# A change to a kernel

A Trainium2 kernel in raw Bass. Each change is traced through the code before it is run; then its result is given, and at the end why.

## The inputs

From the reference program:

~~~python
kernel_name = 'mk_perceiver_d1_seqx_r8_b7f3fa'
~~~

The reference program's inputs, by name, type and shape:

~~~text
x: float32 [16, 64, 128]
ctx_1024: float32 [16, 1601, 128]
L0_xattn_Wq: float32 [128, 128]
L0_xattn_bq: float32 [128]
L0_xattn_Wk: float32 [128, 128]
L0_xattn_bk: float32 [128]
L0_xattn_Wv: float32 [128, 128]
L0_xattn_bv: float32 [128]
L0_xattn_Wo: float32 [128, 128]
L0_xattn_bo: float32 [128]
L0_attn_ln1_w: float32 [128]
L0_attn_ln1_b: float32 [128]
L0_attn_ln2_w: float32 [128]
L0_attn_ln2_b: float32 [128]
L0_attn_in_proj_w: float32 [644, 128]
L0_attn_conv_w: float32 [384, 4]
L0_attn_conv_b: float32 [384]
L0_attn_dt_bias: float32 [4]
L0_attn_A_log: float32 [4]
L0_attn_D_param: float32 [4]
L0_attn_norm_w: float32 [256]
L0_attn_out_proj_w: float32 [128, 256]
L0_attn_fc_w: float32 [512, 128]
L0_attn_fc_b: float32 [512]
L0_attn_proj_w: float32 [128, 512]
L0_attn_proj_b: float32 [128]
L0_ffn_centroid: float32 [8, 128]
L0_ffn_Wg: float32 [8, 128, 342]
L0_ffn_bg: float32 [8, 342]
L0_ffn_W1: float32 [8, 128, 342]
L0_ffn_b1: float32 [8, 342]
L0_ffn_W2: float32 [8, 342, 128]
L0_ffn_b2: float32 [8, 128]
~~~

## The kernel

This version passes the check below. Parts that the changes do not touch are left out, as marked.

~~~python
from contextlib import ExitStack
import concourse.bass as bass
from concourse import mybir
ALU = mybir.AluOpType
ACT = mybir.ActivationFunctionType
AX = mybir.AxisListType
F32 = mybir.dt.float32
BF16 = mybir.dt.bfloat16
P = 128
B, LQ, LK = 16, 64, 1601
H, HD = 16, 8
T = B * LQ
NT = T // P
EPS = 1e-5
G = 4
# ... lines 16 to 21 left out
LKP = NK * P
LKS = 1632
VW, VH = GH * HD + 2, GH - 1
NPROB, NSCORE, NSLOT, NQ = 4, 3, 3, 4
PREFETCH = 3
# ... lines 27 to 33 stand in the diff
V_CW, V_CB, V_D, V_NW, V_FCB = 9, 21, 24, 26, 28
V_BQL = 32
NV = 36
R_BV, R_BO, R_PB, R_ALOG, R_DTB = 0, 128, 256, 384, 388
NR = 392
MH = 4
E, NH, HT = 8, 3, 114
# ... lines 41 to 43 left out
def units_at(i, k):
    found = []
    for b in (i + 1, i + 2):
        lead = {1: 0, 2: 3}.get(b, LEAD)
        found += [(b, u) for u in range(16) if 1 <= b < B and
                  NK * (b - 1) - lead + (lead + 8) * u // 16 == NK * i + k]
    return found
def keys_at(i, k):
    steps = K_STEPS if i else (9, 11)
    return [(i + PREFETCH, steps.index(k))] if k in steps and i + PREFETCH < B else []
def turn_step(i):
    return 9 if i else 10
def tail_at(i, k):
    at = NK * (i - B + 2) + k - TAIL
# ... lines 58 to 60 left out
TOKENS = (0, P, 512, T)
# ... lines 62 to 68 left out
def ring_order():
    order = [("k", 0, 0), ("k", 0, 1), ("x", 0, 0), ("q", 0, 0)]
    order += [("m", 0, u) for u in range(16)] + [("t", 0, 0), ("v", 2, 0), ("v", 2, 1)]
    for i in range(B):
        for k in range(NK):
            order += [("m",) + unit for unit in units_at(i, k)[:1]]
            if k in V_STEPS and 0 < i < B - 2:
# ... lines 76 to 78 left out
            if k == turn_step(i) and i + 1 < B:
# ... lines 80 to 82 left out
RING = {what: n for n, what in enumerate(ring_order())}
# ... lines 84 to 91 left out
def attention(nc, A, keep):
    with ExitStack() as ctx:
        def sb(name, shape, dt=F32):
            return ctx.enter_context(nc.sbuf_tensor(name, shape, dt))
# ... lines 96 to 210 left out
        def _(sp):
# ... lines 212 to 216 left out
            def load_later():
                for to, of in ((keep.iota, A["iota"]), (keep.wo, A["wo"]), (keep.win, A["win"]),
                               (keep.wout, A["wout"]), (keep.wfc, A["wfc"]), (keep.wproj, A["wproj"])):
                    sp.dma_start(to[:], of).then_inc(s_later, 16)
                sp.dma_start(keep.rows[:], A["rows"].to_broadcast([P, NR])).then_inc(s_later, 16)
            sp.wait_ge(s_init, 6)
            for half in HALVES:
                sp.dma_start(k_stack[half + TERM:half + TERM + 2, :, :, :], ones_in[:, :]).then_inc(s_ones, 16)
# ... lines 225 to 237 stand in the diff
                n, done = b % NSLOT, s_stack[b % NSLOT]
                if b >= NSLOT:
                    sp.wait_ge(s_score, 2 * NK * (b - NSLOT + 1))
                if b == 0:
# ... lines 242 to 244 left out
                for t in range(2):
                    if t:
                        at_step(i, H_STEP)
# ... lines 248 to 250 left out
                at_step(i, L_STEP)
# ... lines 252 to 264 left out
            def load_experts(i, k, m, r):
                if m < 2:
                    sp.wait_ge(s_split, B - 1)
                else:
                    sp.wait_ge(s_expert, 2 * (m - 1))
                at_step(i, k)
                rows = slice(32 * r, 32 * r + 32)
                sp.dma_start(ctx_in[rows, m % 2, 0:4 * NH * HT],
                             A["wgu"][rows, 2 * m:2 * m + 2].rearrange("p e g c -> p (e g c)")).then_inc(
                    s_stage[m % 2], 16)
            for i in range(-2, B):
                if i + 2 < B:
                    stack(i, i + 2)
                if i == -2:
                    load(i, 2)
                if i == -1:
                    load(i, 3)
# ... lines 282 to 288 stand in the diff
                    for r in range(4):
                        load_experts(i, 4 + r, 0, r)
                    load_experts(i, 8, 1, 0)
                if i == B - 3:
                    for r in range(4):
                        load_experts(i, 4 + r, 2, r)
# ... lines 295 to 300 stand in the diff
                if i == B - 3:
                    for r in range(1, 4):
                        load_experts(i, 9 + r, 3, r)
            sp.wait_ge(s_later, 7 * 16)
        @block.gpsimd
        def _(pool):
# ... lines 307 to 309 left out
            pool.tensor_tensor(wkv_hi[:], wkv[:], one[:].unsqueeze(2).to_broadcast([P, 2, P]),
                               ALU.mult).then_inc(s_wsplit, 1)
            pool.wait_ge(s_wsplit, 1)
            pool.tensor_tensor(wkv_lo[:], wkv[:], wkv_hi[:], ALU.subtract).then_inc(s_wsplit, 1)
            def split(b):
# ... lines 315 to 321 left out
                else:
                    made = [RING["v", b - 2, 1]] + ([RING["k", b - 2, 1]] if b > 4 else [])
                    if b == 4:
                        spare_made(pool, ("k", 2, 3))
                    pool.wait_ge(s_wide, 1 + max(made))
                pool.tensor_tensor(ctx_hi[:, n, 0:LK], ctx_in[:, n, :], one[:].to_broadcast([P, LK]),
                                   ALU.mult).then_inc(s_splithi, 1)
                pool.wait_ge(s_splithi, b)
                pool.tensor_tensor(ctx_lo[:, n, 0:LK], ctx_in[:, n, :], ctx_hi[:, n, 0:LK],
                                   ALU.subtract).then_inc(s_split, 1)
            def split_keys(b):
# ... lines 333 to 337 left out
                pool.tensor_tensor(k_hi[:, 0:LK], k_full[:, 0:LK], one[:].to_broadcast([P, LK]),
                                   ALU.mult).then_inc(s_khi, 1)
                pool.wait_ge(s_khi, b)
                pool.tensor_tensor(k_lo[:, 0:LK], k_full[:, 0:LK], k_hi[:, 0:LK], ALU.subtract).then_inc(s_klo, 1)
            def lay_queries(b):
# ... lines 343 to 348 left out
                for r in range(2):
                    pool.tensor_scalar(q_cur[:, b % NQ, :, r, :], q_terms[:, :, LQ * b:LQ * b + LQ],
                                       keep.marks[:, r:r + 1], None, ALU.mult).then_inc(s_qcur, 1)
            def low_queries(what):
                _, part, g = what
                toks = slice(TOKENS[part], TOKENS[part + 1])
                spare_emptied(pool, what)
                pool.tensor_tensor(q_terms[:, g, toks], q_full[:, g, toks], q_terms[:, g, toks],
                                   ALU.subtract).then_inc(s_qlow, 1)
# ... lines 358 to 370 left out
            for i in range(B):
                if i + 4 < B:
                    split(i + 4)
                if i + PREFETCH < B:
                    split_keys(i + PREFETCH)
                    lay_queries(i + PREFETCH)
            def split_experts(m):
                pool.wait_ge(s_stage[m % 2], 64 * (m // 2 + 1))
                got = ctx_in[:, m % 2, 0:4 * NH * HT]
                hi = keep.w_hi[:, 2 * m:2 * m + 2].rearrange("p e g c -> p (e g c)")
                lo = keep.w_lo[:, 2 * m:2 * m + 2].rearrange("p e g c -> p (e g c)")
                pool.tensor_tensor(hi, got, one[:].to_broadcast([P, 4 * NH * HT]), ALU.mult).then_inc(s_expert, 1)
                pool.wait_ge(s_expert, 2 * m + 1)
                pool.tensor_tensor(lo, got, hi, ALU.subtract).then_inc(s_expert, 1)
# ... lines 385 to 388 left out
            pool.tensor_tensor(keep.x[:], keep.x[:], keep.rows[:, R_BO:R_BO + P].unsqueeze(1).to_broadcast(
                [P, NT, P]), ALU.add).then_inc(s_xbias, 1)
            pool.tensor_tensor(keep.delta[:], keep.ident[:, 0:LQ].unsqueeze(1).to_broadcast([P, 8, LQ]),
                               keep.ident[:, LQ:P].unsqueeze(1).to_broadcast([P, 8, LQ]), ALU.add).then_inc(s_laid, 1)
            for c in range(2):
                pool.tensor_scalar(keep.skip[:, c, :], keep.ident[:], keep.vecs[:, V_D + c:V_D + c + 1], None,
                                   ALU.mult).then_inc(s_laid, 1)
            for c in range(2):
                pool.tensor_scalar(keep.wout[:, c, :], keep.wout[:, c, :], keep.vecs[:, V_NW + c:V_NW + c + 1], None,
                                   ALU.mult).then_inc(s_laid, 1)
            pool.wait_ge(s_selin, 16)
            pool.tensor_copy(keep.sel[:].rearrange("k h c -> k (h c)"), sel_in).then_inc(s_laid, 1)
# ... lines 401 to 404 left out
        def _(pe):
# ... lines 406 to 413 left out
            def turned_tokens(out, part):
                first = TOKENS[part]
# ... lines 416 to 467 left out
            def maxima(b, u):
                g, part = u // 4, u % 4
# ... lines 470 to 596 left out
        def _(act):
            for to, of in ((keep.vecs, A["vecs"]), (keep.marks, A["marks"])):
                act.dma_start(to[:], of).then_inc(s_const, 16)
# ... lines 600 to 613 left out
            def normalise(t):
                nc.scalar.activation(xn[:, t, :], keep.x[:, t, :], ACT.Identity, bias=shift_x[:, t:t + 1],
                                     scale=rstd[:, t:t + 1]).then_inc(s_xn, 1)
            def first_high():
                w = filled(act, ("q", 0, 0))
                for g in range(G):
                    last = nc.scalar.activation(q_terms[:, g, 0:P], wide[:, w, P * g:P * g + P], ACT.Identity,
                                                bias=keep.vecs[:, V_BQL + g:V_BQL + g + 1],
                                                scale=keep.marks[:, M_LOW:M_LOW + 1])
                last.then_inc(s_qhigh0, 1)
            def empty_spare(what):
# ... lines 625 to 627 left out
                if kind == "v":
                    nk = min(4, NK - 4 * j)
                    to = values[:, b % NSLOT, 4 * j:4 * j + nk, :].rearrange("p k (g c) -> p k g c", g=G)
# ... lines 631 to 638 left out
                else:
# ... lines 640 to 643 left out
                    else:
                        nc.scalar.activation(q_terms[:, j, toks], got, ACT.Identity,
                                             bias=keep.vecs[:, V_BQL + j:V_BQL + j + 1],
                                             scale=keep.marks[:, M_LOW:M_LOW + 1]).then_inc(s_qhigh0, 1)
# ... lines 648 to 656 left out
            nc.scalar.activation(rstd[:], rstd[:], ACT.Sqrt).then_inc(s_sqrt, 1)
# ... lines 658 to 690 left out
            for i in range(B):
                for k in range(NK):
                    m, step = keys_of(k), NK * i + k
                    for p in range(2):
# ... lines 695 to 697 left out
                        nc.scalar.activation(
                            probs[0:m, step % NPROB, :].rearrange("r (g p c) -> r p g c", g=G, p=2)[:, p],
                            score[0:m, (2 * step + p) % NSCORE, :].rearrange("r (g c) -> r g c", g=G), ACT.Exp,
                            scale=HD ** -0.5).then_inc(s_exp, 1)
# ... lines 702 to 707 left out
        def _(dve):
# ... lines 709 to 715 left out
            for half, there in enumerate((s_head, s_ctx[0])):
# ... lines 717 to 719 left out
                dve.tensor_tensor(ctx_lo[:, 0, ks], ctx_in[:, 0, ks], ctx_hi[:, 0, ks],
                                  ALU.subtract).then_inc(s_low0, 1)
            def first_low_keys(half):
# ... lines 723 to 725 left out
                dve.scalar_tensor_tensor(
# ... lines 727 to 729 left out
                    op0=ALU.add, op1=ALU.subtract).then_inc(s_klo0, 1)
# ... lines 731 to 742 left out
            dve.tensor_scalar(rstd[:], mean_var[:, :, 1], EPS, None, ALU.add).then_inc(s_stat, 1)
# ... lines 744 to 746 left out
            dve.scalar_tensor_tensor(out=shift_x[:], in0=mean_var[:, :, 0], scalar=-1.0, in1=rstd[:],
                                     op0=ALU.mult, op1=ALU.mult).then_inc(s_norm, 1)
# ... lines 749 to 777 left out
            def shifts(b):
# ... lines 779 to 783 left out
                dve.scalar_tensor_tensor(out=shift[:, :], in0=shift_hi[:, :],
                                         scalar=keep.marks[0:16, M_SIGN:M_SIGN + 1], in1=wide[0:16, w, 0:P],
                                         op0=ALU.mult, op1=ALU.add).then_inc(s_shift, 1)
                dve.wait_ge(s_shift, b + 1)
                dve.sem_inc(s_by_dve, 1)
            small = [0]
# ... lines 790 to 792 left out
            def settle():
                dve.wait_ge(s_small, small[0])
            def divide(p):
# ... lines 796 to 812 left out
                dve.tensor_tensor(o_tok[:, both, :], o_tok[:, both, :],
                                  keep.rows[:, R_BV:R_BV + P].unsqueeze(1).to_broadcast([P, 2, P]),
                                  ALU.add).then_inc(s_otok, 1)
# ... lines 816 to 881 left out
            dve.wait_ge(s_small, small[0])
def mamba_mlp(nc, A, keep):
    with ExitStack() as ctx:
        def sb(name, shape, dt=F32):
            return ctx.enter_context(nc.sbuf_tensor(name, shape, dt))
# ... lines 887 to 912 left out
        sel, ident_bf, delta, wout_n = keep.sel, keep.ident_bf, keep.delta, keep.wout
# ... lines 914 to 926 left out
        hid = conv
# ... lines 928 to 952 left out
        def _(sp):
            sp.dma_start(keep.w2[:], A["w2"]).then_inc(s["w"], 16)
# ... lines 955 to 959 left out
        def _(pool):
            for t in range(NT):
                pool.wait_ge(s["sq"], t // 4 + 1)
                pool.tensor_scalar(u[:, t, :], x1[:, t, :], mean_var[:, t, 0:1], rstd12[:, 0, t:t + 1],
                                   ALU.subtract, ALU.mult).then_inc(s["u"], 1)
            pool.memset(keep.ones[:], 1.0).then_inc(s["cen"], 1)
            pool.wait_ge(s["w"], 64)
            pool.tensor_tensor(keep.cent_sq[:], keep.cent[:], keep.cent[:], ALU.mult).then_inc(s["cen"], 1)
        @block.tensor
        def _(pe):
# ... lines 970 to 1016 left out
            def spread(c):
# ... lines 1018 to 1020 left out
                for t in range(2):
                    for h in range(MH):
                        at = LQ * (MH * t + h)
                        for b in range(2):
                            first = P * (2 * c + t) + LQ * b
# ... lines 1026 to 1040 left out
            def overlap(h):
                pe.wait_ge(s["silu"], 4 * h + 4)
                for t in range(4 * h, 4 * h + 4):
                    for b in range(2):
                        first = P * t + LQ * b
# ... lines 1046 to 1135 left out
            last.then_inc(s["dots"], 1)
            turn_v(2, 1, TURN_BANK[1])
        @block.scalar
        def _(act):
            def root(n, buf):
                if n > 1:
                    act.wait_ge(s["var"], n - 1)
                nc.scalar.activation(buf, buf, ACT.Sqrt).then_inc(s["sq"], 1)
            def turned(n, h, w, b):
                act.wait_ge(s["vt"], 2 * n + h + 1)
                nc.scalar.activation(vT[:, half(h)], bank(h), ACT.Identity, bias=vecs[:, b:b + 1],
                                     scale=vecs[:, w:w + 1]).then_inc(s["vtc"], 1)
            def last_tap(h, c):
                act.wait_ge(s["mm"], 3 * h + c + 1)
                nc.scalar.activation(conv[:, c, half(h)], bank(MM_BANK[h][c]), ACT.Identity,
                                     bias=vecs[:, V_CB + c:V_CB + c + 1],
                                     scale=vecs[:, V_CW + 4 * c + 3:V_CW + 4 * c + 4]).then_inc(s["tap"], 1)
# ... lines 1153 to 1179 left out
            nc.scalar.activation(decay[:], decay[:], ACT.Exp, bias=keep.marks[:, M_FIRST:M_FIRST + 1],
                                 scale=-1.0).then_inc(s["dts"], 1)
# ... lines 1182 to 1200 left out
            def rms_root(h):
                act.wait_ge(s["r"], 2 * h + 2)
                nc.scalar.activation(rms[:, 4 * h:4 * h + 4], rms[:, 4 * h:4 * h + 4], ACT.Sqrt).then_inc(s["rq"], 1)
# ... lines 1204 to 1225 left out
        def _(dve):
# ... lines 1227 to 1250 left out
            def norm_apply(src, h, n, scales):
                dve.wait_ge(s["sq"], n)
                for t in range(4 * h, 4 * h + 4):
                    dve.tensor_scalar(v[:, t, :], src[:, t, :], mean_var[:, t, 0:1], scales[:, t:t + 1],
                                      ALU.subtract, ALU.mult).then_inc(s["ln"], 1)
            dve.memset(ones[:], 1.0).then_inc(s["ones"], 1)
            def divide_last():
# ... lines 1258 to 1269 left out
                dve.tensor_tensor(o_tok[:], o_tok[:],
                                  rows[:, R_BV:R_BV + P].unsqueeze(1).to_broadcast([P, 2, P]),
                                  ALU.add).then_inc(s["o"], 1)
            def residual_last():
                dve.wait_ge(s["att"], 1)
                dve.tensor_tensor(x1[:, 6:8, :], x1[:, 6:8, :],
                                  bank(7)[:, 0:2 * P].rearrange("p (t c) -> p t c", t=2), ALU.add).then_inc(s["x1"], 1)
            def second_moments():
# ... lines 1278 to 1290 left out
                dve.tensor_tensor(both, w, a, ALU.mult).then_inc(s["var"], 1)
# ... lines 1292 to 1311 left out
            def step(ins):
                n[0] += 1
                ins.then_inc(s["dts"], 1)
                dve.wait_ge(s["dts"], n[0])
# ... lines 1316 to 1343 left out
            for part in range(3):
                to = decay_parts[:, :, MH * part:MH * part + MH]
                if part < 2:
                    count(dve.tensor_copy(to, rest[:]))
                    settle()
                    dve.tensor_tensor(decay_rest[:], rest[:], to, ALU.subtract).then_inc(s["dp"], 1)
                    dve.wait_ge(s["dp"], part + 1)
                    rest = decay_rest
                else:
                    dve.tensor_copy(to, rest[:]).then_inc(s["dp"], 1)
            convolve(1, 2)
            def scan(c):
                dve.wait_ge(s["bcc"], c + 1)
                dve.tensor_tensor_scan(gain[:, c % 2, :], decay_all[:, c % 2, :],
                                       delta[:].rearrange("p c q -> p (c q)"), 0.0,
                                       ALU.mult, ALU.add).then_inc(s["scan"], 1)
            def mixed(c):
# ... lines 1361 to 1365 left out
                for t in (2 * c, 2 * c + 1):
                    dve.tensor_tensor(mix[:, t, :, :], gain[:, c % 2, 256 * (t % 2):256 * (t % 2) + 256].rearrange(
                        "p (h q) -> p h q", h=MH), cb_out(t).unsqueeze(1).to_broadcast(
                        [P, MH, LQ]), ALU.mult).then_inc(s["mix"], 1)
                for t in (2 * c, 2 * c + 1):
                    dve.wait_ge(s["xt"], t + 1)
                    dve.tensor_tensor(dtx[:, t, :].rearrange("p (h c) -> p h c", h=MH),
                                      pt[:, t % 2, 0:2 * P].rearrange("p (h c) -> p h c", h=MH),
                                      dt[:, t, :].unsqueeze(2).to_broadcast([P, MH, 64]),
                                      ALU.mult).then_inc(s["dtx"], 1)
            def gated(h):
                dve.wait_ge(s["zsil"], 2 * h + 2)
                dve.wait_ge(s["ya"], h + 1)
                for c in range(2):
# ... lines 1380 to 1382 left out
                    dve.tensor_tensor(by_batch(y), got, by_batch(zg), ALU.mult).then_inc(s["yc"], 1)
            def rms_request(h):
                tiles = slice(4 * h, 4 * h + 4)
                dve.wait_ge(s["out"], h + 1)
                dve.tensor_scalar(rms[:, tiles], bank(RMS_BANK[h])[:, tiles], 1.0 / 256, EPS,
                                  ALU.mult, ALU.add).then_inc(s["r"], 1)
                dve.wait_ge(s["r"], 2 * h + 1)
                dve.reciprocal(rms[:, tiles], rms[:, tiles]).then_inc(s["r"], 1)
            def joined(h):
                dve.wait_ge(s["rq"], h + 1)
                for t in range(4 * h, 4 * h + 4):
                    dve.scalar_tensor_tensor(out=y1[:, t, :], in0=ps[:, CB_SLOT, tok(t)], scalar=rms[:, t:t + 1],
                                             in1=u[:, t, :], op0=ALU.mult, op1=ALU.add).then_inc(s["y1"], 1)
# ... lines 1396 to 1415 left out
            one_by_one(lambda: dve.tensor_tensor(keep.x[:], x1[:], y1[:], ALU.add),
                       lambda: dve.tensor_tensor(keep.x[:], keep.x[:], rows[:, R_PB:R_PB + P].unsqueeze(
                           1).to_broadcast([P, NT, P]), ALU.add))
            for h in range(2):
                def add(t):
                    dve.wait_ge(s["pr"], t + 1)
                    one_by_one(lambda: dve.tensor_tensor(keep.x[:, t, :], keep.x[:, t, :],
                                                         bank(FC_BANK[h][t % 4])[:, 0:P], ALU.add))
                norm_request(keep.x, h, add)
                norm_apply(keep.x, h, 5 + h, rstd)
            dve.wait_ge(s["dots"], 1)
            count(dve.tensor_copy(keep.dots[:], bank(2)[:, 0:5 * E]))
            one_by_one(lambda: dve.tensor_tensor(keep.norms[:], rstd[:], rstd[:], ALU.mult),
                       lambda: dve.scalar_tensor_tensor(out=keep.norms[:], in0=mean_var[:, :, 1], scalar=float(P),
                                                        in1=keep.norms[:], op0=ALU.mult, op1=ALU.mult))
# ... lines 1431 to 1433 left out
            dve.tensor_tensor(keep.t_lo[:, half(0)], keep.tT[:, half(0)], keep.t_hi[:, half(0)],
                              ALU.subtract).then_inc(s["tsp"], 1)
def experts(nc, A, keep, out):
    with ExitStack() as ctx:
        def sb(name, shape, dt=F32):
            return ctx.enter_context(nc.sbuf_tensor(name, shape, dt))
# ... lines 1440 to 1442 left out
            return ctx.enter_context(nc.semaphore(name))
        tT, ident = keep.tT, keep.ident
        bgu, b2, cent = keep.bgu, keep.b2, keep.cent
        acc = keep.x
# ... lines 1447 to 1457 stand in the diff
        we = sb("we", [P, NT, E])
        weT = sb("weT", [E, NT, P])
        gate = sb("gate", [HT, 2, 512])
        hid = sb("hid_e", [HT, NH, 512])
        hid_hi = sb("hid_hi", [HT, 2, 2, NH, 512], BF16)
        hid_lo = sb("hid_lo", [HT, 2, 2, NH, 512], BF16)
        w2_hi = sb("w2_hi", [HT, E, NH, P], BF16)
        w2_lo = sb("w2_lo", [HT, E, NH, P], BF16)
        one = sb("one3", [HT, 1])
        gu = pb("gu", [P, 2, 2, 512])
        down = pb("down", [P, 2, 512])
        small = pb("small", [P, 2, 512])
        names = "w one gb sp nrm rt top te sel weT wtc gu gate hid hi lo w2s down acc b2"
# ... lines 1471 to 1474 left out
        def per_expert(eng, up, last, route):
            route(0)
            up(0, 0, 0, None, None)
            route(1)
            up(0, 1, 0, (0, 0, 0), None)
            route(2)
            up(1, 0, 1, (0, 1, 0), (0, 0, 0))
            route(3)
            def body(e, par, more):
                up(e, 1, par, (e, 0, par), (e - 1, 1, 1 - par))
                if more:
                    up(e + 1, 0, 1 - par, (e, 1, par), (e, 0, par))
            with eng.Fori(0, E // 2 - 1) as j:
                body(j * 2 + 1, 1, True)
                body(j * 2 + 2, 0, True)
# ... lines 1490 to 1504 stand in the diff
                if step == 0:
                    for t in range(4):
                        last = pe.matmul(small[:, 0, E * t:E * t + E], tT[:, tok(4 + t)], cent[:],
                                         start=True, stop=True)
                    last.then_inc(s["nrm"], 1)
                if step == 3:
                    pe.wait_ge(s["sel"], 1)
                    for t in range(NT):
                        last = pe.transpose(small[0:E, t // 4, tok(t % 4)], we[:, t, :], ident[:])
                    last.then_inc(s["weT"], 1)
                if step == 4:
                    pe.wait_ge(s["wtc"], 2)
                    for t in range(NT):
                        last = pe.matmul(small[:, t // 4, tok(t % 4)], weT[:, t, :], b2[:], start=True, stop=True)
                    last.then_inc(s["b2"], 1)
            def finish(e, h, par, part):
                if part == 0:
                    pe.wait_ge(s["lo"], e * 6 + (3 * h + 3 + 3))
                    pe.wait_ge(s["acc"], e * 2 + (h + 1))
                    if h == 0:
                        pe.wait_ge(s["w2s"], e * 2 + 2)
                w_hi2, w_lo2 = of_expert(w2_hi, e), of_expert(w2_lo, e)
                for t in (2 * part, 2 * part + 1):
                    o = down[:, h, P * t:P * t + P]
                    for n in range(NH):
                        hi, lo = hid_hi[:, par, h, n, P * t:P * t + P], hid_lo[:, par, h, n, P * t:P * t + P]
                        pe.matmul(o, hi, w_hi2[:, n, :], start=(n == 0), stop=False)
                        pe.matmul(o, hi, w_lo2[:, n, :], start=False, stop=False)
# ... lines 1533 to 1538 stand in the diff
                half = slice(512 * h, 512 * h + 512)
                for n in range(NH):
                    w = (3 * h + n) % 2
                    pe.wait_ge(s["hid"], e * 6 + (3 * h + n + 1))
                    for k in range(2):
                        o = gu[0:HT, w, k, :]
                        hi = w_hi[:, bass.ds(e, 1), k, HT * n:HT * n + HT].rearrange("p e c -> p (e c)")
                        lo = w_lo[:, bass.ds(e, 1), k, HT * n:HT * n + HT].rearrange("p e c -> p (e c)")
                        pe.matmul(o, hi, t_hi[:, half], start=True, stop=False)
                        pe.matmul(o, hi, t_lo[:, half], start=False, stop=False)
                        last = pe.matmul(o, lo, t_hi[:, half], start=False, stop=True)
                    last.then_inc(s["gu"], 1)
                    if n == 0 and before:
                        finish(*before, 1)
                    if n == NH - 1 and prev:
# ... lines 1554 to 1561 stand in the diff
            pool.memset(one[:], 1.0).then_inc(s["one"], 1)
            pool.wait_ge(s["one"], 1)
            def split(e):
                got = of_expert(keep.w2, e)
                pool.tensor_tensor(of_expert(w2_hi, e), got, one[:].unsqueeze(2).to_broadcast([HT, NH, P]),
                                   ALU.mult).then_inc(s["w2s"], 1)
                pool.wait_ge(s["w2s"], e * 2 + 1)
# ... lines 1569 to 1577 stand in the diff
                    split(e + 1)
            pool.sem_inc(s["lo"], 3)
            split(0)
            split(1)
            per_expert(pool, low, lambda: None, lambda step: None)
        @block.scalar
# ... lines 1584 to 1594 stand in the diff
                        nc.scalar.copy(weT[:, 4 * h:4 * h + 4, :].rearrange("p t c -> p (t c)"),
                                       small[0:E, h, :]).then_inc(s["wtc"], 1)
            def high(e, h, par, n):
                act.wait_ge(s["hid"], e * 6 + (3 * h + n + 3))
                nc.scalar.copy(hid_hi[:, par, h, n, :], hid[:, n, :]).then_inc(s["hi"], 1)
            def gates(e, h, par, prev, before):
                if h == 0:
                    nc.scalar.copy(gate_bias[:, par, :], bgu[:, bass.ds(e, 1), 0, :].rearrange(
                        "p e c -> p (e c)")).then_inc(s["gb"], 1)
                    act.wait_ge(s["gb"], e + 1)
                for n in range(NH):
                    w = (3 * h + n) % 2
                    act.wait_ge(s["gu"], e * 6 + (3 * h + n + 1))
                    act.wait_ge(s["hid"], e * 6 + (3 * h + n + 1))
                    nc.scalar.activation(gate[:, w, :], gu[0:HT, w, 0, :], ACT.Silu,
                                         bias=gate_bias[:, par, n:n + 1]).then_inc(s["gate"], 1)
                    if n:
# ... lines 1612 to 1618 stand in the diff
            dve.sem_inc(s["acc"], 2)
            second = slice(512, 1024)
            dve.tensor_copy(t_hi[:, second], tT[:, second]).then_inc(s["sp"], 1)
            dve.wait_ge(s["sp"], 1)
            dve.tensor_tensor(t_lo[:, second], tT[:, second], t_hi[:, second], ALU.subtract).then_inc(s["sp"], 1)
            n = [0]
            def step(ins):
                n[0] += 1
                ins.then_inc(s["rt"], 1)
                dve.wait_ge(s["rt"], n[0])
            def per_expert_of(ap):
                return ap.to_broadcast([P, NT, E])
            def route(part):
                if part == 0:
                    for h in range(2):
                        if h:
# ... lines 1635 to 1680 stand in the diff
                    w = (3 * h + n) % 2
                    dve.wait_ge(s["gate"], e * 6 + (3 * h + n + 1))
                    dve.wait_ge(s["lo"], e * 6 + (3 * h + n + 1))
                    dve.scalar_tensor_tensor(
                        out=hid[:, n, :], in0=gu[0:HT, w, 1, :],
                        scalar=bgu[:, bass.ds(e, 1), 1, n:n + 1].rearrange("p e c -> p (e c)"),
# ... lines 1687 to 1698 stand in the diff
def program(nc, A, out):
    with ExitStack() as ctx:
        def sb(name, shape, dt=F32):
            return ctx.enter_context(nc.sbuf_tensor("keep_" + name, shape, dt))
        keep = Keep()
        keep.x = sb("x", [P, NT, P])
        keep.ident = sb("ident", [P, P])
        keep.marks = sb("marks", [P, 5])
        keep.vecs = sb("vecs", [P, NV])
        keep.rows = sb("rows", [P, NR])
        keep.iota = sb("iota", [P, E])
        keep.sums = sb("sums", [P, GH, T])
        keep.wo = sb("wo", [P, P])
        keep.win = sb("win", [P, 644])
        keep.wout = sb("wout", [P, 2, P])
        keep.wfc = sb("wfc", [P, 4 * P])
        keep.wproj = sb("wproj", [P, 4, P])
        keep.w_hi = sb("w_hi", [P, E, 2, NH * HT], BF16)
        keep.w_lo = sb("w_lo", [P, E, 2, NH * HT], BF16)
        keep.delta = sb("delta", [P, 8, LQ])
        keep.skip = sb("skip", [P, 2, P])
        keep.sel = sb("sel", [3 * MH, MH, P], BF16)
        keep.ident_bf = sb("ident_bf", [P, P], BF16)
        keep.stats = sb("stats", [P, NT, 6])
        keep.mean_var = sb("mean_var", [P, NT, 2])
        keep.rstd12 = sb("rstd12", [P, 2, NT])
        keep.var12 = sb("var12", [P, NT])
        attention(nc, A, keep)
        keep.tT = sb("tT", [P, T])
        keep.bgu = sb("bgu", [HT, E, 2, NH])
        keep.b2 = sb("b2", [E, P])
        keep.cent = sb("cent", [P, E])
        keep.cent_sq = sb("cent_sq", [P, E])
        keep.ones = sb("ones", [P, P])
        keep.norms = sb("norms", [P, NT])
        keep.dots = sb("dots", [P, 5 * E])
        keep.t_hi = sb("t_hi", [P, T], BF16)
        keep.t_lo = sb("t_lo", [P, T], BF16)
        keep.w2 = sb("w2", [HT, E, NH, P])
        mamba_mlp(nc, A, keep)
        experts(nc, A, keep, out)
def lay_out(a):
# ... lines 1741 to 1767 left out
    return {
# ... lines 1769 to 1774 left out
        "iota": np.tile(np.arange(E, dtype=f), (P, 1)),
        "sel": c(np.broadcast_to(np.tile(np.eye(MH, dtype=f), (3, 1))[:, :, None], (3 * MH, MH, P))),
# ... lines 1777 to 1786 left out
        "bgu": c(np.stack([g["ffn_bg"], g["ffn_b1"]], 0).reshape(2, E, NH, HT).transpose(3, 1, 0, 2)),
        "w2": c(g["ffn_W2"].reshape(E, NH, HT, P).transpose(2, 0, 1, 3)),
        "b2": c(g["ffn_b2"]),
    }
def kernel(**inputs):
# ... lines 1792 to 1801 left out
    return np.asarray(r.results[0]["out_0"]).reshape(B, LQ, P)
~~~

## The check

Each version is built for the chip and then run in the instruction-level simulator with its race detector on. The run must end, and the outputs must be finite and agree with the reference within bounds. A version can fail by a data race, a semaphore race, a deadlock, NaN or inf, wrong values, a read of memory that it has not written, or a refusal by the build. The simulator fills memory that was never written with NaN and refuses most reads of bytes that still belong to an earlier tile. The race detector takes semaphore waits and drains, with what follows from them, as order. Queue order serves between TensorE's matmuls and transposes, except in the row-tile case below; on another engine it does not order a compute instruction's write after an earlier compute instruction's read, whatever the distance. It also counts as data races, when nothing orders them, two engines on one PSUM bank and 32-partition quadrant, reads included; two matmuls from different row tiles of one tiling mode into one bank and quadrant; and two Pool instructions in which different Q7 cores both read or both write the same 16 partitions, the cores being counted from each operand's start partition. A wait on an engine's compute instruction covers its earlier compute instructions. Most reads of SBUF or PSUM bytes last written under another tensor's name are refused, padding included.

## Change 1, to the kernel above

~~~diff
--- before.py
+++ after.py
@@ -27,7 +27,7 @@
 LEAD = 5
 M_LOW, M_SIGN, M_FIRST = 2, 3, 4
 V_STEPS, K_STEPS = (2, 5), (6, 8)
-H_STEP, L_STEP, C_STEP = 1, 3, 5
+H_STEP, L_STEP, C_STEPS = 1, 3, (8, 9, 11, 12)
 TAIL = 10
 NSPARE = 4
 V_BK, V_BQ, V_LN1W, V_LN1B, V_LN2W, V_LN2B = 0, 1, 5, 6, 7, 8
@@ -225,13 +225,13 @@
             def at_step(i, k):
                 if i >= 1:
                     sp.wait_ge(s_score, 2 * (NK * i + k))
-            def load(i, b):
+            def load(i, b, quarters=range(4)):
                 if b == 2:
                     sp.wait_ge(s_low0, 2)
                 else:
                     sp.wait_ge(s_split, b - 2)
-                for r in range(4):
-                    at_step(i, C_STEP + r)
+                for r in quarters:
+                    at_step(i, C_STEPS[r])
                     rows = slice(32 * r, 32 * r + 32)
                     sp.dma_start(ctx_in[rows, b % 2, :], A["ctx"][rows, b, :]).then_inc(s_ctx[b % 2], 16)
             def stack(i, b):
@@ -282,7 +282,7 @@
                 if i == 0:
                     load_later()
                 if 4 <= i + 5 < B:
-                    load(i, i + 5)
+                    load(i, i + 5, (0, 1))
                 if i == B - 4:
                     sp.dma_start(sel_in, A["sel"].rearrange("k h c -> k (h c)")).then_inc(s_selin, 16)
                 if i == B - 4:
@@ -295,6 +295,8 @@
                     load_experts(i, 8, 3, 0)
                 if 1 <= i + 1 < B:
                     put_shift(i + 1)
+                if 4 <= i + 5 < B:
+                    load(i, i + 5, (2, 3))
                 if i == B - 4:
                     for r in range(1, 4):
                         load_experts(i, 9 + r, 1, r)
@@ -1447,11 +1449,10 @@
         gate_bias = sb("gate_bias", [HT, 2, NH])
         t_hi, t_lo, norms = keep.t_hi, keep.t_lo, keep.norms
         w_hi, w_lo = keep.w_hi, keep.w_lo
-        dist2 = sb("dist2", [P, NT, E])
+        dist = sb("dist", [P, NT, E])
         top = sb("top", [P, NT, 8])
         top_i = sb("top_i", [P, NT, 8], mybir.dt.uint32)
         top_f = sb("top_f", [P, NT, 2])
-        far = sb("far", [P, NT, 2])
         wts = sb("wts", [P, NT, 2])
         gap = sb("gap", [P, NT])
         pick = sb("pick", [P, NT, E])
@@ -1490,15 +1491,17 @@
             route(4)
             body(E - 1, 1, False)
             last()
+        def last_out(t):
+            return (down[:, 1] if t < 2 else small[:, 0])[:, P * (t % 2):P * (t % 2) + P]
         def of_expert(buf, e):
             return buf[:, bass.ds(e, 1)].rearrange("p e n c -> p (e n) c")
         @block.sync
         def _(sp):
             rows_out = out.rearrange("(t p) d -> p t d", p=P)
-            for h in range(2):
-                sp.wait_ge(s["acc"], 2 * E + 1 + h)
-                sp.dma_start(rows_out[:, 4 * h:4 * h + 4, :], acc[:, 4 * h:4 * h + 4, :]).then_inc(s["w"], 16)
-            sp.wait_ge(s["w"], 2 * 16)
+            for first, tiles, weighed in ((0, 4, 1), (4, 2, 3), (6, 2, 5)):
+                sp.wait_ge(s["acc"], 2 * E + weighed)
+                sp.dma_start(rows_out[:, first:first + tiles, :], acc[:, first:first + tiles, :]).then_inc(s["w"], 16)
+            sp.wait_ge(s["w"], 3 * 16)
         @block.tensor
         def _(pe):
             def route(step):
@@ -1533,6 +1536,25 @@
                         last = pe.matmul(o, lo, w_hi2[:, n, :], start=False, stop=(n == NH - 1))
                 if part:
                     last.then_inc(s["down"], 1)
+            def finish_last():
+                w_hi2, w_lo2 = of_expert(w2_hi, E - 1), of_expert(w2_lo, E - 1)
+                pe.wait_ge(s["lo"], 6 * E + 2)
+                pe.wait_ge(s["acc"], 2 * E)
+                pe.wait_ge(s["sel"], 2)
+                for t in range(4):
+                    o = last_out(t)
+                    for n in range(NH - 1):
+                        hi, lo = hid_hi[:, 1, 1, n, P * t:P * t + P], hid_lo[:, 1, 1, n, P * t:P * t + P]
+                        pe.matmul(o, hi, w_hi2[:, n, :], start=(t % 2 == 0 and n == 0), stop=False,
+                                  skip_group_check=True)
+                        pe.matmul(o, hi, w_lo2[:, n, :], start=False, stop=False, skip_group_check=True)
+                        pe.matmul(o, lo, w_hi2[:, n, :], start=False, stop=False, skip_group_check=True)
+                pe.wait_ge(s["hid"], 6 * E + 2)
+                for t in range(4):
+                    last = pe.matmul(last_out(t), hid[:, NH - 1, P * t:P * t + P], keep.w2[:, E - 1, NH - 1, :],
+                                     start=False, stop=True, skip_group_check=True)
+                    if t % 2:
+                        last.then_inc(s["down"], 1)
             def up(e, h, par, prev, before):
                 if isinstance(e, int) and e == 0 and h == 1:
                     pe.wait_ge(s["sp"], 2)
@@ -1554,8 +1576,7 @@
                         finish(*prev, 0)
             def last_ones():
                 finish(E - 1, 0, 1, 1)
-                finish(E - 1, 1, 1, 0)
-                finish(E - 1, 1, 1, 1)
+                finish_last()
             per_expert(pe, up, last_ones, route)
         @block.gpsimd
         def _(pool):
@@ -1569,9 +1590,9 @@
                 pool.tensor_tensor(of_expert(w2_lo, e), got, of_expert(w2_hi, e), ALU.subtract).then_inc(s["w2s"], 1)
             def low(e, h, par, prev, before):
                 for n in range(NH):
-                    pool.wait_ge(s["hi"], e * 6 + (3 * h + n + 1))
                     if isinstance(e, int) and e == E - 1 and h == 1 and n == NH - 1:
                         return
+                    pool.wait_ge(s["hi"], e * 6 + (3 * h + n + 1))
                     pool.tensor_tensor(hid_lo[:, par, h, n, :], hid[:, n, :], hid_hi[:, par, h, n, :],
                                        ALU.subtract).then_inc(s["lo"], 1)
                 if h == 1 and not isinstance(e, int):
@@ -1584,11 +1605,8 @@
         def _(act):
             def route(step):
                 if step == 0:
-                    act.wait_ge(s["top"], NT + 1)
-                    nc.scalar.activation(far[:], far[:], ACT.Sqrt).then_inc(s["te"], 1)
-                if step == 1:
-                    act.wait_ge(s["rt"], 5)
-                    nc.scalar.activation(gap[:], gap[:], ACT.Tanh, scale=0.5).then_inc(s["te"], 1)
+                    act.wait_ge(s["rt"], 4)
+                    nc.scalar.activation(dist[:], dist[:], ACT.Sqrt).then_inc(s["te"], 1)
                 if step == 3:
                     act.wait_ge(s["weT"], 1)
                     for h in range(2):
@@ -1612,7 +1630,10 @@
                         high(e, h, par, n - 1)
                     elif prev:
                         high(*prev, NH - 1)
-            per_expert(act, gates, lambda: high(E - 1, 1, 1, NH - 1), route)
+                    if n == 0 and h == 1 and isinstance(e, int) and e == 0:
+                        act.wait_ge(s["rt"], 5)
+                        nc.scalar.activation(gap[:], gap[:], ACT.Tanh, scale=0.5).then_inc(s["te"], 1)
+            per_expert(act, gates, lambda: None, route)
         @block.vector
         def _(dve):
             dve.sem_inc(s["hid"], 2)
@@ -1635,46 +1656,52 @@
                             dve.wait_ge(s["nrm"], 1)
                         dots = small[:, 0, 0:4 * E] if h else keep.dots[:, E:5 * E]
                         step(dve.scalar_tensor_tensor(
-                            out=dist2[:, 4 * h:4 * h + 4, :], in0=dots.rearrange("p (t e) -> p t e", e=E),
+                            out=dist[:, 4 * h:4 * h + 4, :], in0=dots.rearrange("p (t e) -> p t e", e=E),
                             scalar=-2.0, in1=keep.dots[:, 0:E].unsqueeze(1).to_broadcast([P, 4, E]),
                             op0=ALU.mult, op1=ALU.add))
-                    step(dve.tensor_tensor(dist2[:], dist2[:], per_expert_of(norms[:].unsqueeze(2)), ALU.add))
-                    step(dve.tensor_scalar(dist2[:], dist2[:], 1e-12, None, ALU.max))
-                    for t in range(NT):
-                        dve.max(top[:, t, :], dist2[:, t, :]).then_inc(s["top"], 1)
-                    dve.wait_ge(s["top"], NT)
-                    dve.tensor_copy(far[:], top[:, :, 0:2]).then_inc(s["top"], 1)
-                    for t in range(NT):
-                        last = dve.max_index(top_i[:, t, :], top[:, t, :], dist2[:, t, :])
-                    last.then_inc(s["top"], 1)
-                    dve.wait_ge(s["te"], 1)
-                    step(dve.tensor_tensor(gap[:], far[:, :, 1], far[:, :, 0], ALU.subtract))
+                    step(dve.tensor_tensor(dist[:], dist[:], per_expert_of(norms[:].unsqueeze(2)), ALU.add))
+                    step(dve.tensor_scalar(dist[:], dist[:], 1e-12, None, ALU.max))
                 if part == 4:
                     dve.wait_ge(s["b2"], 1)
                     dve.wait_ge(s["acc"], 2 * E - 1)
                     dve.tensor_tensor(acc[:], acc[:], small[:].rearrange("p h (t c) -> p (h t) c", c=P),
                                       ALU.add).then_inc(s["sel"], 1)
                     dve.wait_ge(s["sel"], 2)
-                if part != 2:
-                    return
-                dve.wait_ge(s["top"], NT + 2)
-                step(dve.tensor_copy(top_f[:], top_i[:, :, 0:2]))
-                dve.wait_ge(s["te"], 2)
-                step(dve.tensor_scalar(wts[:, :, 0], gap[:], -0.5, 0.5, ALU.mult, ALU.add))
-                step(dve.tensor_scalar(wts[:, :, 1], gap[:], 0.5, 0.5, ALU.mult, ALU.add))
-                for k, to in ((0, pick), (1, we)):
-                    step(dve.tensor_tensor(to[:], per_expert_of(keep.iota[:].unsqueeze(1)),
-                                           per_expert_of(top_f[:, :, k:k + 1]), ALU.is_equal))
-                    step(dve.tensor_tensor(to[:], to[:], per_expert_of(wts[:, :, k:k + 1]), ALU.mult))
-                dve.tensor_tensor(we[:], we[:], pick[:], ALU.add).then_inc(s["sel"], 1)
-                dve.wait_ge(s["sel"], 1)
+            def choose(h, n):
+                if (h, n) == (0, 1):
+                    dve.wait_ge(s["te"], 1)
+                    for t in range(NT):
+                        dve.max(top[:, t, :], dist[:, t, :]).then_inc(s["top"], 1)
+                    dve.wait_ge(s["top"], NT)
+                    step(dve.tensor_tensor(gap[:], top[:, :, 1], top[:, :, 0], ALU.subtract))
+                elif (h, n) == (0, 2):
+                    for t in range(NT):
+                        last = dve.max_index(top_i[:, t, :], top[:, t, :], dist[:, t, :])
+                    last.then_inc(s["top"], 1)
+                elif (h, n) == (1, 0):
+                    dve.wait_ge(s["top"], NT + 1)
+                    step(dve.tensor_copy(top_f[:], top_i[:, :, 0:2]))
+                    for k, to in ((0, pick), (1, we)):
+                        step(dve.tensor_tensor(to[:], per_expert_of(keep.iota[:].unsqueeze(1)),
+                                               per_expert_of(top_f[:, :, k:k + 1]), ALU.is_equal))
+                elif (h, n) == (1, 1):
+                    dve.wait_ge(s["te"], 2)
+                    step(dve.tensor_scalar(wts[:, :, 0], gap[:], -0.5, 0.5, ALU.mult, ALU.add))
+                    step(dve.tensor_scalar(wts[:, :, 1], gap[:], 0.5, 0.5, ALU.mult, ALU.add))
+                elif (h, n) == (1, 2):
+                    for k, to in ((0, pick), (1, we)):
+                        step(dve.tensor_tensor(to[:], to[:], per_expert_of(wts[:, :, k:k + 1]), ALU.mult))
+                    dve.tensor_tensor(we[:], we[:], pick[:], ALU.add).then_inc(s["sel"], 1)
+                    dve.wait_ge(s["sel"], 1)
+            def weigh_tile(e, h, t, made):
+                k = 4 * h + t
+                return dve.scalar_tensor_tensor(
+                    out=acc[:, k, :], in0=made,
+                    scalar=we[:, k, bass.ds(e, 1)], in1=acc[:, k, :], op0=ALU.mult, op1=ALU.add)
             def weigh(e, h, par):
                 dve.wait_ge(s["down"], e * 2 + (h + 1))
                 for t in range(4):
-                    k = 4 * h + t
-                    last = dve.scalar_tensor_tensor(
-                        out=acc[:, k, :], in0=down[:, h, P * t:P * t + P],
-                        scalar=we[:, k, bass.ds(e, 1)], in1=acc[:, k, :], op0=ALU.mult, op1=ALU.add)
+                    last = weigh_tile(e, h, t, down[:, h, P * t:P * t + P])
                 last.then_inc(s["acc"], 1)
             def hidden(e, h, par, prev, before):
                 for n in range(NH):
@@ -1687,12 +1714,13 @@
                         in1=gate[:, w, :], op0=ALU.add, op1=ALU.mult).then_inc(s["hid"], 1)
                     if n == 0 and before:
                         weigh(*before)
+                    if isinstance(e, int) and e == 0:
+                        choose(h, n)
             def last_ones():
-                dve.wait_ge(s["hi"], 6 * E)
-                dve.tensor_tensor(hid_lo[:, 1, 1, NH - 1, :], hid[:, NH - 1, :], hid_hi[:, 1, 1, NH - 1, :],
-                                  ALU.subtract).then_inc(s["lo"], 1)
                 weigh(E - 1, 0, 1)
-                weigh(E - 1, 1, 1)
+                for t in range(4):
+                    dve.wait_ge(s["down"], 2 * E + t // 2)
+                    weigh_tile(E - 1, 1, t, last_out(t)).then_inc(s["acc"], 1)
             per_expert(dve, hidden, last_ones, route)
 class Keep:
     pass
~~~

### Trace

1. Hunks in order.
- `C_STEP` becomes `C_STEPS = (8, 9, 11, 12)`.
- `load` gains `quarters`, and the main call splits into (0, 1) and, after `put_shift`, (2, 3). It touches `ctx_in`, `s_ctx`, `s_score`.
- `dist2` becomes `dist`, and `far` goes.
- `last_out` maps tiles to `down[:, 1]` and `small[:, 0]`.
- The output leaves in three DMAs on `s["acc"]` and `s["w"]`.
- `finish_last` replaces PE's `finish(E - 1, 1, ...)`.
- Pool `low` returns before its `hi` wait.
- ACT takes Sqrt over `dist`, Tanh moves into `gates`, and the last `high` goes.
- DVE routing moves into `choose(h, n)`; `weigh_tile` and a new `last_ones` follow.

2. Context loads, with NK = 13 (1601 keys in tiles of 128). At i = -1, `load(-1, 4, ...)` runs both halves and `at_step` does not wait. At i = 5, b = 10: quarters 0 and 1 wait for `s_score` 146 and 148, `put_shift(6)` follows, then quarters 2 and 3 wait for 152 and 154. At i = 10, b = 15 is the last. Can the shift DMA now come too late and close a cycle? Before it, SP formerly waited to step 8 and now to step 9, both scores of batch i; the shift is for batch i + 1. Quarters 2 and 3 wait on steps 11 and 12 of batch i, which need only the shift of batch i. The body of `put_shift` is left out.

3. The consumer: `split(i + 4)` in Pool's iteration i, so context i + 5 is wanted in iteration i + 1. Its last quarter is issued at step 12 of batch i. The next SP item, `stack(i + 1, i + 3)`, waits for `s_score` 26(i + 1), later still than step 12. The guard `sp.wait_ge(s_split, b - 2)` is kept in both calls, so `ctx_in[:, b % 2]` is not overwritten early.

4. Routing start. DVE part 0 makes four `step`s: two distance halves, the norm add, the clamp. Thus `rt` = 4, which ACT awaits before Sqrt in place (`te` 1). `choose(0, 1)` waits for `te` 1, runs eight `max` (`top` 8, awaited), then writes `gap` as `rt` 5. `choose(0, 2)` runs eight `max_index` and brings `top` to 9; `choose(1, 0)` waits for NT + 1 = 9, which covers the earlier seven as well. Every read of `top`, `top_i` and `top_f` has a wait in front. Selecting on roots rather than squares keeps the order, short of rounding ties, and `gap` is still the difference of two roots.

5. Could Tanh in `gates(0, 1)` deadlock against `hidden`? ACT at (0, 1, 0) waits for `gu` 4 and `hid` 4, issues Silu, then `high(0, 0, 0, 2)` waits for `hid` 5, then `rt` 5. DVE reaches `hid` 5 with hidden(0, 0, 2), after `choose(0, 1)` has made `rt` 5. DVE's hidden(0, 1, 0) needs `gate` 4, issued before Tanh. hidden(0, 1, 1) needs `gate` 5, issued after Tanh, whose wait is already met. `choose(1, 1)` then finds `te` 2. No cycle exists there.

6. The remaining `choose` work: `wts` are `rt` 9 and 10, the two products 11 and 12, then `sel` 1, awaited. `weigh(0, 0)` comes in hidden(1, 0) at n = 0, after this, so `we` is ready. PE's route(3) waits for `sel` 1 and sits after up(1, 0); that `up` needs `hid`, `lo` and `acc` counts that DVE supplies without waiting on route(3).

7. Low parts. `lo` begins at 3. Pool for (E - 1, 1) makes n = 0 and 1: 3 + 42 + 3 + 2 = 50 = 6E + 2, what `finish_last` awaits. Pool's last `hi` wait is 42 + 3 + 2 = 47; ACT's total without the removed `high` is 47. The removed DVE wait for 48 was the only use of that count. DVE's largest `lo` wait is 48, below 50. `finish(E - 1, 0, 1, 0)` awaits 48, also met.

8. PE operands in `finish_last`. Order for `hid_hi` n = 0, 1 comes through Pool's `hi` wait and its `lo` increment. `w2_hi` and `w2_lo` are covered by the `w2s` 16 wait in `finish(E - 1, 0, 1, 0)`, earlier on PE. `keep.w2` is read directly now. Pool's split(7) reads it and raises `w2s` after, so the load's order reaches PE through Pool, which already had to follow the DMA; the mamba DMA lines are partly left out. `hid[:, 2]` is fp32 against fp32 `keep.w2`, both on 114 partitions; fp32 pairs already stand in `small`'s `tT` and `cent` matmul. DVE starts `hid` at 2, so its last write gives 2 + 48 = 50 = 6E + 2, the PE wait. No later writer of `hid` exists.

9. PSUM banks. `down[:, 1]` last held (E - 2, 1); weighing that brings `acc` to 2 + 12 + 2 = 16 = 2E, which PE awaits. DVE does it in hidden(E - 1, 1) at n = 0, after PE's `finish(before, 1)`. `small[:, 0]` is last read by route(4), completing as `sel` 2, also awaited. Does the odd tile lose its sum for lack of `start`? The Trainium skill's PSUM page states that a first matmul clears bits across the 2 KiB bank and that a later one without the flag overwrites clear bits. Tile 0 starts with columns 0:128, clearing 128:256; tile 1 then overwrites and accumulates. Tiles 2 and 3 repeat that in `small[:, 0]`. No second start interrupts an open sum, and the closing four use `start=False`.

10. Reads against writes. `down` is 2E - 1 after finish(E - 1, 0), 2E after tile 1, 2E + 1 after tile 3. DVE waits for 2E + t // 2, hence 16, 16, 17, 17. While DVE reads `down[:, 1]`, PE may write `small[:, 0]`: different banks. weigh(E - 1, 0) reads `down[:, 0]`, which PE no longer writes. Reading `acc[4..7]` after DVE's own earlier write is ordered by the PE wait on `acc` 2E followed by `down`.

11. Output. `acc` is 2E + 1 after weigh(E - 1, 0), then 2E + 2 to 2E + 5 tile by tile. SP waits for 2E + 1 (tiles 0 to 3), 2E + 3 (4, 5), 2E + 5 (6, 7). The final `w` wait takes all 48, so sharing one semaphore leaves nothing ambiguous. Losing `far` shrinks SBUF, and `dist` keeps `dist2`'s size.

12. No fault was found. The riskiest access is the shared-bank accumulation in `last_out`, closed by `start=(t % 2 == 0 and n == 0)` with the `acc` and `sel` waits. What remains is builder acceptance of the fp32 matmul ending a bf16 sum and of `skip_group_check`, plus unseen lines of `put_shift`. The forecast is a pass.

Verdict before the run: it passes the check (chance of passing: 86 in 100).

### Result

The version passed the check. It also gave the right result on a Trainium2 chip.

## Why change 1 passed

A near version failed with a data race:

~~~text
PsumBankConflict: PSUM bank conflict (core 0): DVE READ(down) and the earlier PE WRITE(down) both use PSUM bank 5, partitions 0-31, and nothing orders them: the earlier instruction is PE instruction #5911 and engine DVE is only synchronized with PE instructions through #5908.
Prior Instruction I-10170 :  PE Matmult out=[dt.float32@down_set+896:[[1024, 128], [1, 128]]] in=[dt.float32@keep_w2_set+2944:[[3072, 114], [1, 128]], dt.float32@hid_e_set+1408:[[1536, 114], [1, 128]]] start_tensor_calc=False stop_tensor_calc=True tile_size=(128, 128) tile_position=(0, 0)  update:S[e_down]++1
[cut]
~~~

From that version to this one:

~~~diff
--- before.py
+++ after.py
@@ -1492,4 +1492,6 @@
             body(E - 1, 1, False)
             last()
+        def last_out(t):
+            return (down[:, 1] if t < 2 else small[:, 0])[:, P * (t % 2):P * (t % 2) + P]
         def of_expert(buf, e):
             return buf[:, bass.ds(e, 1)].rearrange("p e n c -> p (e n) c")
@@ -1539,16 +1541,19 @@
                 pe.wait_ge(s["lo"], 6 * E + 2)
                 pe.wait_ge(s["acc"], 2 * E)
+                pe.wait_ge(s["sel"], 2)
                 for t in range(4):
-                    o = down[:, 1, P * t:P * t + P]
+                    o = last_out(t)
                     for n in range(NH - 1):
                         hi, lo = hid_hi[:, 1, 1, n, P * t:P * t + P], hid_lo[:, 1, 1, n, P * t:P * t + P]
-                        pe.matmul(o, hi, w_hi2[:, n, :], start=(t == 0 and n == 0), stop=False, skip_group_check=True)
+                        pe.matmul(o, hi, w_hi2[:, n, :], start=(t % 2 == 0 and n == 0), stop=False,
+                                  skip_group_check=True)
                         pe.matmul(o, hi, w_lo2[:, n, :], start=False, stop=False, skip_group_check=True)
                         pe.matmul(o, lo, w_hi2[:, n, :], start=False, stop=False, skip_group_check=True)
                 pe.wait_ge(s["hid"], 6 * E + 2)
                 for t in range(4):
-                    pe.matmul(down[:, 1, P * t:P * t + P], hid[:, NH - 1, P * t:P * t + P],
-                              keep.w2[:, E - 1, NH - 1, :], start=False, stop=True,
-                              skip_group_check=True).then_inc(s["down"], 1)
+                    last = pe.matmul(last_out(t), hid[:, NH - 1, P * t:P * t + P], keep.w2[:, E - 1, NH - 1, :],
+                                     start=False, stop=True, skip_group_check=True)
+                    if t % 2:
+                        last.then_inc(s["down"], 1)
             def up(e, h, par, prev, before):
                 if isinstance(e, int) and e == 0 and h == 1:
@@ -1586,7 +1591,7 @@
             def low(e, h, par, prev, before):
                 for n in range(NH):
-                    pool.wait_ge(s["hi"], e * 6 + (3 * h + n + 1))
                     if isinstance(e, int) and e == E - 1 and h == 1 and n == NH - 1:
                         return
+                    pool.wait_ge(s["hi"], e * 6 + (3 * h + n + 1))
                     pool.tensor_tensor(hid_lo[:, par, h, n, :], hid[:, n, :], hid_hi[:, par, h, n, :],
                                        ALU.subtract).then_inc(s["lo"], 1)
@@ -1689,13 +1694,13 @@
                     dve.tensor_tensor(we[:], we[:], pick[:], ALU.add).then_inc(s["sel"], 1)
                     dve.wait_ge(s["sel"], 1)
-            def weigh_tile(e, h, t):
+            def weigh_tile(e, h, t, made):
                 k = 4 * h + t
                 return dve.scalar_tensor_tensor(
-                    out=acc[:, k, :], in0=down[:, h, P * t:P * t + P],
+                    out=acc[:, k, :], in0=made,
                     scalar=we[:, k, bass.ds(e, 1)], in1=acc[:, k, :], op0=ALU.mult, op1=ALU.add)
             def weigh(e, h, par):
                 dve.wait_ge(s["down"], e * 2 + (h + 1))
                 for t in range(4):
-                    last = weigh_tile(e, h, t)
+                    last = weigh_tile(e, h, t, down[:, h, P * t:P * t + P])
                 last.then_inc(s["acc"], 1)
             def hidden(e, h, par, prev, before):
@@ -1715,6 +1720,6 @@
                 weigh(E - 1, 0, 1)
                 for t in range(4):
-                    dve.wait_ge(s["down"], 2 * E + t)
-                    weigh_tile(E - 1, 1, t).then_inc(s["acc"], 1)
+                    dve.wait_ge(s["down"], 2 * E + t // 2)
+                    weigh_tile(E - 1, 1, t, last_out(t)).then_inc(s["acc"], 1)
             per_expert(dve, hidden, last_ones, route)
 class Keep:
~~~

The riskiest place is the last expert's output, where DVE weighs one tile while PE still finishes others. `last_out` puts tiles 0 and 1 in `down[:, 1]` and tiles 2 and 3 in `small[:, 0]`. `s["down"]` rises only when `t % 2`, from 15 to 16 and then 17, and DVE waits for `2 * E + t // 2`: 16, 16, 17, 17. So PE has finished with a bank before DVE reads it.

The near version kept all four tiles in `down[:, 1]` and counted each, so DVE read after one tile. The message names the PE write at offset 896 = 512 + 3 · 128, tile 3, with DVE synchronised only through #5908 against #5911. The DVE read is likely tile 0. Different columns do not help: the message and the Trainium skill's PSUM page both judge by bank and 32-partition quadrant.

`pe.wait_ge(s["sel"], 2)` protects the borrowed `small` bank from the read in route 4, and `start=(t % 2 == 0 and n == 0)` opens each bank once.

The same diff moves Pool's `hi` wait below its return. Above it, Pool would await 48 where ACT's printed lines make 47; by the code that would hang, not run separately.

The trace in hindsight. The forecast was right. Step 10 decided it, with 9: separate banks and waits of 16, 16, 17, 17.

Step 6 is false in "hid, lo and acc counts that DVE supplies": `lo` is raised by Pool in `low` and by `pool.sem_inc(s["lo"], 3)`; its conclusion stands.

Step 7 is false in "the only use of that count": before the change Pool also awaited `hi` 42 + 3 + 2 + 1 = 48 ahead of its return, and that wait had to move too. The step's 47 for Pool's new last wait is correct.

The builder doubts in step 12, an fp32 matmul closing a bf16 sum and `skip_group_check`, are settled by the pass, and the result on the chip was right. Step 2 on `put_shift` and part of step 8 on the `keep.w2` load rested on left-out lines.

To carry over. When a consumer starts on part of a PSUM result earlier, check that the producer's remaining writes go to another bank or 32-partition quadrant, not merely to other columns, and that the semaphore rises only after the last write to the bank and quadrant being read. When a producer's last increment is dropped, recount every engine's waits on it.
